# A change to a kernel

A Trainium2 kernel in raw Bass. Each change is traced through the code before it is run; then its result is given, and at the end why.

## The inputs

From the reference program:

~~~python
kernel_name = 'mk_gnn_preln_d1_gnn_r8_eb6b12'
_drawn_inputs = setup_inputs
def setup_inputs(seed: int=0):
    np.random.seed(seed)
    _w = jnp.asarray
    def _rec_inputs():
        import jax
        import jax.numpy as jnp
        _gk = jax.random.key(seed)
        x = -0.0003713 + 1 * jax.random.normal(jax.random.fold_in(_gk, 1), (12500, 128), jnp.float32)
        src = jax.random.randint(jax.random.fold_in(_gk, 2), (400000,), 0, 12500, jnp.int32)
        dst = jnp.minimum((12500 * jax.random.uniform(jax.random.fold_in(_gk, 3), (400000,)) ** 2.0).astype(jnp.int32), 99999)
        _o = jnp.argsort(dst, stable=True)
        src = src[_o]
        dst = dst[_o]
        edge_attr_64 = -8.16379e-05 + 0.999858 * jax.random.normal(jax.random.fold_in(_gk, 12), (400000, 64), jnp.float32)
        return (x, src, dst, edge_attr_64)
    x, src, dst, edge_attr_64 = _rec_inputs()
    def _L0_gnn_setup():
        import jax, jax.numpy as jnp
        import numpy as np
        N_NODES = 12500
        N_EDGES = 200000
        NDIM_IN = 128
        EDIMS = 64
        NDIM_OUT = 128
        NUM_HEADS = 4
        HEAD_DIM = NDIM_OUT // NUM_HEADS
        key = jax.random.key(seed)
        ks = jax.random.split(key, 10)
        in_dim = NDIM_IN + EDIMS
        b1 = float(np.sqrt(6.0 / (in_dim + NDIM_OUT)))
        b2 = float(np.sqrt(6.0 / (NDIM_OUT + NDIM_OUT)))
        bav = float(np.sqrt(6.0 / (NUM_HEADS + HEAD_DIM)))
        return {'nfeats': jax.random.normal(ks[0], (N_NODES, NDIM_IN), dtype=jnp.float32), 'efeats': jax.random.normal(ks[1], (N_EDGES, EDIMS), dtype=jnp.float32), 'src': jax.random.randint(ks[2], (N_EDGES,), 0, N_NODES, dtype=jnp.int32), 'dst': jax.random.randint(ks[3], (N_EDGES,), 0, N_NODES, dtype=jnp.int32), 'W_proj_w': jax.random.uniform(ks[4], (NDIM_OUT, in_dim), jnp.float32, -b1, b1), 'W_proj_b': jnp.zeros((NDIM_OUT,), jnp.float32), 'attn_vec': jax.random.uniform(ks[5], (NUM_HEADS, HEAD_DIM), jnp.float32, -bav, bav), 'W_out_w': jax.random.uniform(ks[6], (NDIM_OUT, NDIM_OUT), jnp.float32, -b2, b2), 'W_out_b': jnp.zeros((NDIM_OUT,), jnp.float32), 'ln_gamma': jnp.ones((NDIM_OUT,), jnp.float32), 'ln_beta': jnp.zeros((NDIM_OUT,), jnp.float32)}
    _L0_gnn_all = _L0_gnn_setup()
    _L0_gnn_in = {k: v for k, v in _L0_gnn_all.items() if k in ('W_proj_w', 'W_proj_b', 'attn_vec', 'W_out_w', 'W_out_b', 'ln_gamma', 'ln_beta')}
    del _L0_gnn_all
    return {'x': x, 'src': src, 'dst': dst, 'edge_attr_64': edge_attr_64, 'L0_gnn_W_proj_w': _L0_gnn_in['W_proj_w'], 'L0_gnn_W_proj_b': _L0_gnn_in['W_proj_b'], 'L0_gnn_attn_vec': _L0_gnn_in['attn_vec'], 'L0_gnn_W_out_w': _L0_gnn_in['W_out_w'], 'L0_gnn_W_out_b': _L0_gnn_in['W_out_b'], 'L0_gnn_ln_gamma': _L0_gnn_in['ln_gamma'], 'L0_gnn_ln_beta': _L0_gnn_in['ln_beta']}
def setup_inputs(seed=0):
    import zlib
    import numpy as np
    out = dict(_drawn_inputs(seed))
    spreads = {'L0_gnn_W_proj_b': (0.0, 0.1),
     'L0_gnn_W_out_b': (0.0, 0.1),
     'L0_gnn_ln_gamma': (1.0, 0.2),
     'L0_gnn_ln_beta': (0.0, 0.1)}
    factors = {}
    for name, (base, spread) in spreads.items():
        noise = np.random.default_rng([zlib.crc32(name.encode()), seed]).standard_normal(out[name].shape)
        drawn = base * np.exp(spread * noise) if base else spread * noise
        out[name] = jnp.asarray(drawn.astype(out[name].dtype))
    for name, factor in factors.items():
        out[name] = (out[name] * factor).astype(out[name].dtype)
    return out
~~~

## The kernel

This version passes the check below. Parts that the changes do not touch are left out, as marked.

~~~python
from contextlib import ExitStack
import concourse.bass as bass
from concourse import mybir
P = 128
HEADS = 4
D = 128
ED = 64
HD = D // HEADS
TW = D + HEADS
UW = TW + 1
TILES = 25
GH = HEADS * TILES
SE = TILES * P
CT = 3
CHUNKS = -(-TILES // CT)
LAG = 6
BIG = 1.0e30
EPS = 1e-5
UNROLL = 4
GRP = 4
ALU = mybir.AluOpType
ACT = mybir.ActivationFunctionType
F32 = mybir.dt.float32
# ... lines 24 to 38 stand in the diff
    LEFT = range(2 + TURNS * UNROLL, NS)
    with ExitStack() as ctx:
        def sb(name, shape, dt=F32):
# ... lines 42 to 49 stand in the diff
        agg_ps = ps[2:5]
        lt_ps, pw_ps, sm_ps = ps[5], ps[6], ps[7]
        UC = max((BLK + 1) * UW, NC * TW)
        U = sb("U", [P, UC])
        h = sb("h", [P, NC * D])
        WK = max(2 * TILES * UW + 2 * SE, 4 * SE + 1, NC * D)
        work = sb("work", [P, WK])
        G = [work[:, q * TILES * UW:(q + 1) * TILES * UW].rearrange("p (t w) -> p t w", w=UW) for q in range(2)]
        ef_sb = [work[0:ED, 2 * TILES * UW + q * SE:2 * TILES * UW + (q + 1) * SE] for q in range(2)]
        ncrel_all = sb("ncrel_all", [P, TILES, NS])
# ... lines 60 to 80 left out
        hot = sb("hot", [1, P])
        dr = sb("dr", [1, HEADS])
        dr2 = sb("dr2", [1, HEADS])
# ... lines 84 to 91 stand in the diff
        wx = sb("wx", [P, TW])
        we = sb("we", [ED, TW])
        wnat = sb("wnat", [P, D + ED])
        ablk = sb("ablk", [P, HEADS])
        bcol = sb("bcol", [P, 1])
        bwide = sb("bwide", [P, P])
        ones = sb("ones", [P, P])
        bias = sb("bias", [P, TW])
        wo = sb("wo", [P, D])
# ... lines 101 to 114 stand in the diff
        boffs = sb("boffs", [P, TILES], I32)
        base = sb("base", [P, TILES])
        ids_flat = ncrel_all[:].rearrange("p t s -> p (t s)")
        LB = BLK * HEADS
# ... lines 119 to 122 left out
        rowi = sb("rowi", [P, BLK], I32)
        s_w = sem("s_w")
        s_blk = sem("s_blk")
# ... lines 126 to 142 stand in the diff
        s_z = sem("s_z")
        s_u0 = sem("s_u0")
        s_meta = [sem(f"s_meta{q}") for q in range(2)]
# ... lines 146 to 170 left out
        s_agg = sem("s_agg")
        s_acc = sem("s_acc")
# ... lines 173 to 232 stand in the diff
                    sp.wait_ge(s_add, (s - 1) * CHUNKS)
                    settle(sp)
# ... lines 235 to 243 left out
                if peel and s == 0:
                    sp.wait_ge(s_boff, 16)
                settle(sp)
                sp.dma_start(boff[q][:], boff_dram[bass.ds(s, 1), :]).then_inc(s_off[q], 16)
                if not peel or s >= 2:
                    sp.wait_ge(s_r, (s - 1) * 5)
                    settle(sp)
# ... lines 251 to 259 stand in the diff
            for s in LEFT:
# ... lines 261 to 279 stand in the diff
            pool.wait_ge(s_const, 1)
            pool.affine_select(out=ident[:], in_=ones[:], compare_op=ALU.is_equal, fill=0.0, base=0,
                               pattern=[[-1, P]], channel_multiplier=1).then_inc(s_const, 1)
            pool.affine_select(out=tri[:], in_=ones[:], compare_op=ALU.is_gt, fill=0.0, base=0,
# ... lines 284 to 290 stand in the diff
                    if not isinstance(s, int) or s >= 2:
                        pool.wait_ge(s_agg, (s - 2) * TILES + chunk_tiles(c)[-1] + 1)
# ... lines 293 to 299 left out
            with nc.Fori(0, TURNS, engines=(pool.engine,), hint_back_edge=True) as k:
                for j in range(UNROLL):
                    gathers(k * UNROLL + 2 + j, j % 2, k * (UNROLL // 2) + 1 + j // 2)
            for s in LEFT:
# ... lines 304 to 362 stand in the diff
                peel = isinstance(s, int)
                if c == 0:
# ... lines 365 to 367 left out
                bank = e_ps[(q * CHUNKS + c) % 2]
                for i, t in enumerate(chunk_tiles(c)):
                    mm = pe.matmul(bank[:, i * TW:(i + 1) * TW], ef_sb[q][:, t * P:(t + 1) * P], we[:],
                                   start=True, stop=True)
                mm.then_inc(s_e, 1)
            def attention(u, step):
                if step == 0:
# ... lines 375 to 377 left out
                    pe.transpose(lt_ps[0:GH, 0:P], lc[:], ident[:]).then_inc(s_lt, 1)
# ... lines 379 to 438 left out
            for s in LEFT:
                period(s, s % 2, s // 2, more=s + 1 < NS)
            period(NS, NS % 2, 0, new=False, more=False)
# ... lines 442 to 531 stand in the diff
            dve.wait_ge(s_u0, 2)
            def add_chunk(s, q, turn, c):
# ... lines 534 to 537 left out
                dve.tensor_tensor(rows, rows,
                                  e_ps[(q * CHUNKS + c) % 2][:, 0:len(ts) * TW].rearrange("p (t w) -> p t w", w=TW),
                                  ALU.add).then_inc(s_add, 1)
            def node_ids(s, q):
# ... lines 542 to 545 left out
                dve.tensor_tensor(started[:], cur, before, ALU.not_equal).then_inc(s_id, 1)
                if not peel or s >= 2:
                    dve.wait_ge(s_agg, (s - 1) * TILES)
# ... lines 549 to 664 left out
            def period(s, q, turn, offs, new=True, att=True, old=True, cur=True):
                if old and offs is None:
                    offs = offsets(q, turn - 1)
                for c in range(CHUNKS):
# ... lines 669 to 699 left out
                        node_ids(s, q)
                    if new and c == 6:
                        cuts(s, q, turn)
                return offs
            period(0, 0, 0, None, att=False, old=False, cur=False)
            period(1, 1, 0, None, old=False)
            with nc.Fori(0, TURNS, engines=(dve.engine,), hint_back_edge=True) as k:
                for j in range(UNROLL):
                    offs = period(k * UNROLL + 2 + j, j % 2, k * (UNROLL // 2) + 1 + j // 2, offs if j else None)
            for i, s in enumerate(LEFT):
                offs = period(s, s % 2, s // 2, offs if i else None)
# ... lines 711 to 716 stand in the diff
            dve.tensor_scalar(den3, ub[:, :, D:TW], 1.0 / BIG, None, ALU.max).then_inc(s_n, 1)
            dve.tensor_scalar(empty[:], ub[:, :, D], 0.0, float(4 * N), ALU.is_equal, ALU.mult).then_inc(s_n, 1)
            dve.wait_ge(s_n, 2)
            dve.reciprocal(rden[:], den[:]).then_inc(s_n, 1)
            dve.tensor_tensor(rowf[:], empty[:], ub[:, :, UW - 1], ALU.add).then_inc(s_n, 1)
            dve.wait_ge(s_n, 4)
            dve.tensor_copy(rowi[:], rowf[:]).then_inc(s_n, 1)
            dve.wait_ge(s_n, 5)
            for b in range(BLK):
# ... lines 726 to 777 stand in the diff
                    act.wait_ge(s_sel, (s - 1) * CHUNKS)
                    act.wait_ge(s_r, (s - 1) * 5)
                act.copy(ncrel[q][:], ncrel_all[:, :, bass.ds(s, 1)].rearrange("p t o -> p (t o)")).then_inc(s_ncr, 1)
            def select(v, q, cc):
# ... lines 782 to 788 left out
                for i, t in enumerate(ts):
                    act.activation(dist[par][:, i, :], iota[:], ACT.Abs, bias=ncrel[q][:, t:t + 1]).then_inc(s_dist, 1)
# ... lines 791 to 794 left out
                act.activation(sel[cc % 3][:, 0:len(ts), :], dist[par][:, 0:len(ts), :], ACT.Relu,
                               bias=1.0, scale=-1.0).then_inc(s_sel, 1)
# ... lines 797 to 823 left out
            with nc.Fori(0, TURNS, engines=(act.engine,), hint_back_edge=True) as k:
                for j in range(UNROLL):
                    period(k * UNROLL + 2 + j, j % 2)
            for s in LEFT:
# ... lines 828 to 846 stand in the diff
    ns = E // SE
    padded = np.pad(dst, 1, constant_values=-1)
    t = lambda a: a.reshape(ns, TILES, P).transpose(0, 2, 1)
    meta = np.concatenate([t(src), t(dst), t(padded[:E])], axis=2)
    after = lambda n, k: padded[k::n][:E // n, None]
# ... lines 852 to 856 left out
    named = dict(x=x, meta=meta, seg=seg, dq=dq, ef=ef, w_nat=W_proj_w, w_t=W_proj_w.T, b_proj=row(W_proj_b),
                 attn=attn_vec, wo_t=W_out_w.T, b_out=row(W_out_b), gamma=row(ln_gamma), beta=row(ln_beta))
    return {f"in_{k}": np.ascontiguousarray(v) for k, v in named.items()}
def kernel(**inputs):
# ... lines 861 to 863 left out
    ins = {k.replace("L0_gnn_", ""): np.asarray(v) for k, v in inputs.items()}
# ... lines 865 to 870 left out
~~~

## The check

Each version is built for the chip and then run in the instruction-level simulator with its race detector on. The run must end, and the outputs must be finite and agree with the reference within bounds. A version can fail by a data race, a semaphore race, a deadlock, NaN or inf, wrong values, a read of memory that it has not written, or a refusal by the build. The simulator fills memory that was never written with NaN and refuses most reads of bytes that still belong to an earlier tile.

## Change 1, to the kernel above

~~~diff
--- before.py
+++ after.py
@@ -24,15 +24,13 @@
 I32 = mybir.dt.int32
 def chunk_tiles(c):
     return range(c * CT, min(c * CT + CT, TILES))
-def node_rows(n):
-    return max(p for p in range(1, P + 1) if n % p == 0)
 def gnn_layer(nc, x, meta, seg, dq, ef, w_nat, w_t, b_proj, attn, wo_t, b_out, gamma, beta, out):
     N = x.shape[0]
     NS = meta.shape[0]
-    NP = node_rows(N)
-    NC = N // NP
-    assert 3 + UNROLL <= NS <= P and NC % GRP == 0
-    NG = NC // GRP
+    NC = -(-N // P)
+    FULL = N // P
+    assert 3 + UNROLL <= NS <= P and NC > GRP
+    NG = -(-NC // GRP)
     BLK = -(-min(N, NS * SE) // P)
     NT = NS * TILES
     TURNS = (NS - 3) // UNROLL
@@ -42,8 +40,8 @@
             return ctx.enter_context(nc.sbuf_tensor(name, shape, dt))
         def sem(name):
             return ctx.enter_context(nc.semaphore(name))
-        table = nc.dram_tensor("table_dram", (N, TW), F32, kind="Internal").ap()
-        neigh = nc.dram_tensor("neigh_dram", (N, D), F32, kind="Internal").ap()
+        table = nc.dram_tensor("table_dram", (NC * P, TW), F32, kind="Internal").ap()
+        neigh = nc.dram_tensor("neigh_dram", (NC * P, D), F32, kind="Internal").ap()
         boff_dram = nc.dram_tensor("boff_dram", (NS, TILES), I32, kind="Internal").ap()
         ps = [ctx.enter_context(nc.psum_tensor(f"ps{i}", [P, 512], F32)) for i in range(8)]
         e_ps = ps[0:2]
@@ -84,8 +82,9 @@
         rr = sb("rr", [1, HEADS])
         r1 = sb("r1", [1, HEADS])
         fac = sb("fac", [P, HEADS])
-        dist = [sb(f"dist{i}", [P, CT, 2 * P]) for i in range(2)]
-        sel = [sb(f"sel{i}", [P, CT, 2 * P]) for i in range(3)]
+        selmem = sb("selmem", [P, 5 * CT * 2 * P])
+        mats = [selmem[:, i * CT * 2 * P:(i + 1) * CT * 2 * P].rearrange("p (t n) -> p t n", n=2 * P) for i in range(5)]
+        dist, sel = mats[0:2], mats[2:5]
         ident = sb("ident", [P, P])
         tri = sb("tri", [P, P])
         iota = sb("iota", [P, 2 * P])
@@ -101,14 +100,15 @@
         bo = sb("bo", [1, D])
         gam = sb("gam", [P, D])
         bet = sb("bet", [P, D])
-        stats = sb("stats", [P, GRP, 6])
+        stats = sb("stats", [P, 2, GRP, 6])
         mv = sb("mv", [P, NC, 2])
         sd = sb("sd", [P, NC])
         rstd = sb("rstd", [P, NC])
         nmr = sb("nmr", [P, NC])
+        eps = sb("eps", [P, 1])
         colT = [sb(f"colT{i}", [P, GRP * P]) for i in range(2)]
-        act_o = [sel[i][:].rearrange("p t n -> p (t n)")[:, 0:GRP * D] for i in range(2)]
-        res = [dist[i][:].rearrange("p t n -> p (t n)")[:, 0:GRP * D] for i in range(2)]
+        act_o = [selmem[:, i * GRP * D:(i + 1) * GRP * D] for i in range(4)]
+        res = [selmem[:, i * GRP * D:(i + 1) * GRP * D] for i in range(4, 7)]
         off = sb("off", [P, 1])
         cst = sb("cst", [P, TILES], I32)
         bint = sb("bint", [P, TILES], I32)
@@ -126,17 +126,22 @@
         s_pass = {e: sem(f"s_pass{i}") for i, e in enumerate(
             (nc.sync.engine, nc.gpsimd.engine, nc.tensor.engine, nc.vector.engine))}
         s_const = sem("s_const")
-        s_x = sem("s_x")
         s_dq = sem("s_dq")
-        s_a = sem("s_a")
+        s_wc = sem("s_wc")
         s_aw = sem("s_aw")
+        s_h0 = sem("s_h0")
+        s_st = sem("s_st")
+        s_sq = sem("s_sq")
+        s_nm = sem("s_nm")
         s_ac = sem("s_ac")
         s_hT = sem("s_hT")
         s_hTc = sem("s_hTc")
         s_hp = sem("s_hp")
         s_tab = sem("s_tab")
         s_tout = sem("s_tout")
+        s_first = sem("s_first")
         s_seg = sem("s_seg")
+        s_rel = sem("s_rel")
         s_segt = sem("s_segt")
         s_segc = sem("s_segc")
         s_boff = sem("s_boff")
@@ -173,60 +178,59 @@
         s_usc = sem("s_usc")
         s_n = sem("s_n")
         s_nb = sem("s_nb")
-        s_sca = sem("s_sca")
-        s_zin = sem("s_zin")
-        s_y = sem("s_y")
+        s_w0 = sem("s_w0")
+        s_xd = sem("s_xd")
+        s_sca = [sem(f"s_sca{i}") for i in range(4)]
+        s_zin = [sem(f"s_zin{i}") for i in range(4)]
         s_yT = sem("s_yT")
         s_yTc = sem("s_yTc")
         s_o = sem("s_o")
         s_re = sem("s_re")
-        s_dv = sem("s_dv")
-        s_sq = sem("s_sq")
+        s_dst = sem("s_dst")
+        s_dsq = sem("s_dsq")
+        s_dnm = sem("s_dnm")
+        s_norm = sem("s_norm")
         s_res = sem("s_res")
-        s_out = [sem(f"s_out{i}") for i in range(2)]
+        s_out = [sem(f"s_out{i}") for i in range(3)]
         block = ctx.enter_context(nc.Block())
-        x_cols = x.rearrange("(p c) d -> p (c d)", c=NC)
-        out_cols = out.rearrange("(p c) d -> p (c d)", c=NC)
-        XL = 5 if NC % 5 == 0 and (NC // 5) % GRP == 0 else 1
-        XC = NC // XL
+        def cols_of(dram, c0, c1):
+            return dram[c0 * P:c1 * P, :].rearrange("(c p) d -> p c d", p=P)
+        def cols_in(sbuf, c0, c1, w=D):
+            return sbuf[:, c0 * w:c1 * w].rearrange("p (c d) -> p c d", d=w)
+        def group(g):
+            return g * GRP, min(GRP, NC - g * GRP)
+        x_cuts = [0] + list(range(GRP, NC - 4 * GRP, 5 * GRP)) + [NC]
+        x_piece = [max(i for i in range(len(x_cuts) - 1) if x_cuts[i] <= g * GRP) for g in range(NG)]
+        s_x = [sem(f"s_x{i}") for i in range(len(x_cuts) - 1)]
+        TP = 5
         WLOADS = 13
         dq_v = work[:, 0:SE + 1].bitcast(I32)
         st_v = work[:, SE + 1:2 * SE + 1]
         c_v = work[:, 2 * SE + 1:3 * SE + 1]
         nc_v = work[:, 3 * SE + 1:4 * SE + 1]
-        BPT = 512 // NS if NS >= 8 else 4
-        BT = min(BPT, 4)
+        BT = min(512 // NS, 4)
         NBT = -(-TILES // BT)
-        SB_STEPS = 9
+        SCAN_SLOT, BASE_SLOT, IDS_SLOT = 2, 5, 8
+        SLOTS = max(NG + 4, IDS_SLOT + NBT + 1)
+        def load_nodes(eng, dst, c0, c1, arrived):
+            if min(c1, FULL) > c0:
+                eng.dma_start(cols_in(dst, c0, min(c1, FULL)), cols_of(x, c0, min(c1, FULL))).then_inc(arrived, 16)
+            if c1 > FULL:
+                eng.dma_start(dst[0:N - FULL * P, FULL * D:NC * D], x[FULL * P:N, :]).then_inc(arrived, 16)
+        def count_nodes(c0, c1):
+            return (min(c1, FULL) > c0) + (c1 > FULL)
+        def scattered(g):
+            return sum(max(0, min(GRP, BLK - GRP * i)) for i in range(g % 4, g + 1, 4))
         def settle(eng):
             eng.sem_inc(s_pass[eng.engine], 1)
         @block.sync
         def _(sp):
-            for c in range(XL):
-                sp.dma_start(h[0:NP, c * XC * D:(c + 1) * XC * D],
-                             x_cols[:, c * XC * D:(c + 1) * XC * D]).then_inc(s_x, 16)
-                sp.wait_ge(s_x, 16 * (c + 1))
-                if c == 0:
-                    sp.dma_start(wnat[:], w_nat).then_inc(s_w, 16)
-                    sp.dma_start(wx[:, 0:D], w_t[0:D, :]).then_inc(s_w, 16)
-                    sp.dma_start(we[:, 0:D], w_t[D:D + ED, :]).then_inc(s_w, 16)
-                    sp.wait_ge(s_blk, 1)
-                    for i in range(HEADS):
-                        sp.dma_start(ablk[i * HD:(i + 1) * HD, i:i + 1],
-                                     attn[i:i + 1, :].rearrange("a d -> d a")).then_inc(s_w, 16)
-                    sp.dma_start(bcol[:], b_proj.rearrange("a d -> d a")).then_inc(s_w, 16)
-                    sp.dma_start(bias[:, 0:D], b_proj.to_broadcast([P, D])).then_inc(s_w, 16)
-                    sp.dma_start(wo[:], wo_t).then_inc(s_w, 16)
-                    sp.dma_start(bo[:], b_out).then_inc(s_w, 16)
-                    sp.dma_start(gam[:], gamma.to_broadcast([P, D])).then_inc(s_w, 16)
-                    sp.dma_start(bet[:], beta.to_broadcast([P, D])).then_inc(s_w, 16)
+            for i in range(len(x_cuts) - 1):
+                if x_cuts[i + 1] == NC:
+                    sp.wait_ge(s_h0, 1)
+                load_nodes(sp, h, x_cuts[i], x_cuts[i + 1], s_x[i])
+                if i == 0:
                     sp.dma_start(dq_v[0:NS, :], dq).then_inc(s_dq, 16)
-            sp.wait_ge(s_seg, 8)
-            sp.dma_start(boff_dram, boffs[0:NS, :]).then_inc(s_boff, 16)
-            sp.wait_ge(s_tab, NG)
-            sp.dma_start(table.rearrange("(p c) w -> p (c w)", c=NC), U[0:NP, 0:NC * TW]).then_inc(s_tout, 16)
-            sp.wait_ge(s_u0, 1)
-            sp.dma_start(neigh.rearrange("(p c) d -> p (c d)", c=NC), U[0:NP, 0:NC * D]).then_inc(s_z, 16)
             def loads(s, q):
                 peel = isinstance(s, int)
                 if not peel or s >= 2:
@@ -251,9 +255,17 @@
                     sp.wait_ge(s_cut, (s - 1) * 4)
                 settle(sp)
                 sp.dma_start(seg_sb[q][:], seg[bass.ds(s, 1)].rearrange("o r e -> (o r) e")).then_inc(s_seg_in[q], 16)
+            sp.wait_ge(s_seg, 6)
+            sp.dma_start(boff_dram, boffs[0:NS, :]).then_inc(s_boff, 16)
+            for g in range(0, NG, TP):
+                sp.wait_ge(s_tab, min(g + TP, NG))
+                c0, c1 = g * GRP, min((g + TP) * GRP, NC)
+                sp.dma_start(cols_of(table, c0, c1), cols_in(U, c0, c1, TW)).then_inc(s_tout, 16)
             sp.wait_ge(s_segt, 1 + NBT)
             loads(0, 0)
             loads(1, 1)
+            sp.wait_ge(s_u0, 1)
+            sp.dma_start(cols_of(neigh, 0, NC), cols_in(U, 0, NC)).then_inc(s_z, 16)
             with nc.Fori(0, TURNS, engines=(sp.engine,), hint_back_edge=True) as k:
                 for j in range(UNROLL):
                     loads(k * UNROLL + 2 + j, j % 2)
@@ -261,19 +273,29 @@
                 loads(s, s % 2)
             sp.wait_ge(s_agg, NT)
             sp.wait_ge(s_add, NS * CHUNKS)
-            sp.dma_start(work[0:NP, 0:NC * D], x_cols).then_inc(s_x, 16)
-            sp.wait_ge(s_sca, 16 * BLK)
-            for c in range(XL):
-                sp.dma_start(U[0:NP, c * XC * D:(c + 1) * XC * D],
-                             neigh.rearrange("(p c) d -> p (c d)", c=NC)[:, c * XC * D:(c + 1) * XC * D]
-                             ).then_inc(s_zin, 16)
-                sp.wait_ge(s_zin, 16 * (c + 1))
-            for g in range(NG):
-                sp.wait_ge(s_res, 3 * (g + 1))
-                sp.dma_start(out_cols[:, g * GRP * D:(g + 1) * GRP * D],
-                             res[g % 2][0:NP, :]).then_inc(s_out[g % 2], 16)
-            for i in range(2):
-                sp.wait_ge(s_out[i], 16 * ((NG + 1 - i) // 2))
+            load_nodes(sp, work, 0, FULL, s_xd)
+            if NC > FULL:
+                sp.wait_ge(s_w0, 1)
+                load_nodes(sp, work, FULL, NC, s_xd)
+            STORE_LAG = 6
+            for g in range(NG + STORE_LAG):
+                if g < NG:
+                    if g * GRP < BLK:
+                        sp.wait_ge(s_sca[g % 4], 16 * scattered(g))
+                    c0, k = group(g)
+                    sp.dma_start(cols_in(U, c0, c0 + k), cols_of(neigh, c0, c0 + k)).then_inc(s_zin[g % 4], 16)
+                if g >= STORE_LAG:
+                    j = g - STORE_LAG
+                    c0, k = group(j)
+                    sp.wait_ge(s_res, 3 * (j + 1))
+                    full = min(k, FULL - c0)
+                    if full > 0:
+                        sp.dma_start(cols_of(out, c0, c0 + full), cols_in(res[j % 3], 0, full)).then_inc(s_out[j % 3], 16)
+                    if full < k:
+                        sp.dma_start(out[FULL * P:N, :],
+                                     res[j % 3][0:N - FULL * P, full * D:k * D]).then_inc(s_out[j % 3], 16)
+            for i in range(3):
+                sp.wait_ge(s_out[i], 16 * sum(count_nodes(group(j)[0], sum(group(j))) for j in range(i, NG, 3)))
         @block.gpsimd
         def _(pool):
             pool.memset(ones[:], 1.0).then_inc(s_const, 1)
@@ -284,7 +306,14 @@
                                pattern=[[1, P]], channel_multiplier=-1).then_inc(s_const, 1)
             pool.iota(iota[:], pattern=[[1, 2 * P]], base=0, channel_multiplier=0,
                       allow_small_or_imprecise_dtypes=True).then_inc(s_const, 1)
-            pool.wait_ge(s_tout, 16)
+            pool.wait_ge(s_dq, 16)
+            pool.tensor_tensor(st_v[0:NS, :], dq_v[0:NS, 1:SE + 1], dq_v[0:NS, 0:SE], ALU.not_equal).then_inc(s_first, 1)
+            pool.wait_ge(s_seg, 7)
+            pool.tensor_tensor(nc_v[0:NS, :].rearrange("p (t e) -> p t e", e=P),
+                               base[0:NS, :].unsqueeze(2).to_broadcast([NS, TILES, P]),
+                               c_v[0:NS, :].rearrange("p (t e) -> p t e", e=P), ALU.subtract).then_inc(s_rel, 1)
+            pool.wait_ge(s_segt, 1 + NBT)
+            pool.wait_ge(s_tout, 16 * -(-NG // TP))
             def gathers(s, q, turn):
                 pool.wait_ge(s_meta[q], (turn + 1) * 16)
                 for c in range(CHUNKS):
@@ -304,59 +333,60 @@
                 gathers(s, s % 2, s // 2)
             pool.wait_ge(s_z, 16)
             for b in range(BLK):
+                g = b // GRP
+                if b % GRP == 0 and g >= 4:
+                    pool.wait_ge(s_sca[g % 4], 16 * scattered(g - 4))
                 pool.wait_ge(s_nb, b + 1)
                 pool.indirect_dma_start(neigh, bass.IndirectOffsetOnAxis(ap=rowi[:, b:b + 1], axis=0),
                                         U[:, b * UW:b * UW + D], None,
-                                        bounds_check=N - 1, oob_is_err=False).then_inc(s_sca, 16)
-            for c in range(XL):
-                pool.wait_ge(s_zin, 16 * (c + 1))
-                for g in range(c * XC // GRP, (c + 1) * XC // GRP):
-                    a, e = g * GRP * D, (g + 1) * GRP * D
-                    pool.tensor_tensor(h[0:NP, a:e], h[0:NP, a:e], U[0:NP, a:e], ALU.add).then_inc(s_y, 1)
+                                        bounds_check=N - 1, oob_is_err=False).then_inc(s_sca[g % 4], 16)
         @block.tensor
         def _(pe):
             pe.wait_ge(s_const, 4)
             pe.wait_ge(s_w, 16 * WLOADS)
             pe.matmul(ps[7][:, 0:HEADS], wnat[:, 0:D], ablk[:], start=True, stop=True)
             pe.matmul(ps[7][0:ED, 4:4 + HEADS], wnat[:, D:D + ED], ablk[:], start=True, stop=True)
-            pe.wait_ge(s_a, 2)
+            pe.wait_ge(s_wc, 2)
             pe.matmul(ps[7][:, 8:8 + HEADS], bwide[:], ablk[:], start=True, stop=True).then_inc(s_aw, 1)
-            def turn_group(g, src, ready, value, done, free, freed):
-                pe.wait_ge(ready, value)
+            def transposes(g):
+                c0, k = group(g)
+                pe.wait_ge(s_ac, g + 1)
                 if g >= 2:
-                    pe.wait_ge(free, freed)
-                for i in range(GRP):
-                    j = (g * GRP + i) * D
-                    mm = pe.transpose(ps[g % 2][:, i * NP:(i + 1) * NP], src[0:NP, j:j + D], ident[0:NP, 0:NP])
-                mm.then_inc(done, 1)
-            def rows_group(g):
+                    pe.wait_ge(s_hTc, g - 1)
+                for i in range(k):
+                    mm = pe.transpose(ps[g % 2][:, i * P:(i + 1) * P], h[:, (c0 + i) * D:(c0 + i + 1) * D], ident[:])
+                mm.then_inc(s_hT, 1)
+            def table_rows(g):
                 pe.wait_ge(s_hTc, g + 1)
                 if g == 0:
-                    pe.wait_ge(s_a, 5)
+                    pe.wait_ge(s_wc, 5)
                 if g >= 2:
                     pe.wait_ge(s_tab, g - 1)
-                for i in range(GRP):
+                for i in range(group(g)[1]):
                     bank = ps[2 + 2 * (g % 2) + i // 2]
-                    mm = pe.matmul(bank[0:NP, (i % 2) * TW:(i % 2) * TW + TW],
-                                   colT[g % 2][:, i * NP:(i + 1) * NP], wx[:], start=True, stop=True)
+                    mm = pe.matmul(bank[:, (i % 2) * TW:(i % 2) * TW + TW],
+                                   colT[g % 2][:, i * P:(i + 1) * P], wx[:], start=True, stop=True)
                 mm.then_inc(s_hp, 1)
-            for g in range(NG + 1):
-                if g < NG:
-                    turn_group(g, h, s_ac, g + 1, s_hT, s_hTc, g - 1)
-                if g >= 1:
-                    rows_group(g - 1)
-            pe.wait_ge(s_seg, 2)
-            pe.matmul(ps[6][0:NS, 0:1], tri[0:NS, 0:NS], c_v[0:NS, SE - 1:SE], start=True, stop=True).then_inc(s_segt, 1)
-            pe.wait_ge(s_seg, SB_STEPS)
-            for b in range(NBT):
-                if b >= 2:
-                    pe.wait_ge(s_segc, b - 1)
-                if b < 2:
-                    pe.wait_ge(s_hTc, NG)
-                for i, t in enumerate(range(b * BT, min(b * BT + BT, TILES))):
-                    mm = pe.transpose(ps[b % 2][:, i * NS:(i + 1) * NS], nc_v[0:NS, t * P:(t + 1) * P],
-                                      ident[0:NS, 0:NS])
-                mm.then_inc(s_segt, 1)
+            for sl in range(SLOTS):
+                if sl < NG:
+                    transposes(sl)
+                if 1 <= sl <= NG:
+                    table_rows(sl - 1)
+                if sl == SCAN_SLOT + 1:
+                    pe.wait_ge(s_seg, 1)
+                    pe.wait_ge(s_wc, 5)
+                    pe.matmul(ps[6][0:NS, 0:1], tri[0:NS, 0:NS], c_v[0:NS, SE - 1:SE], start=True,
+                              stop=True).then_inc(s_segt, 1)
+                b = sl - IDS_SLOT
+                if 0 <= b < NBT:
+                    if b == 0:
+                        pe.wait_ge(s_rel, 1)
+                    if b >= 2:
+                        pe.wait_ge(s_segc, b - 1)
+                    for i, t in enumerate(range(b * BT, min(b * BT + BT, TILES))):
+                        mm = pe.transpose(ps[6 + b % 2][:, i * NS:(i + 1) * NS], nc_v[0:NS, t * P:(t + 1) * P],
+                                          ident[0:NS, 0:NS])
+                    mm.then_inc(s_segt, 1)
             pe.wait_ge(s_segc, NBT)
             pe.wait_ge(s_tab, NG)
             def edge_part(s, q, turn, c):
@@ -442,90 +472,107 @@
             period(NS + 1, (NS + 1) % 2, 0, new=False, att=False, cur=False, more=False)
             for g in range(NG + 1):
                 if g < NG:
-                    turn_group(g, h, s_y, g + 1, s_yT, s_yTc, g - 1)
+                    c0, k = group(g)
+                    pe.wait_ge(s_zin[g % 4], 16 * (g // 4 + 1))
+                    if g >= 2:
+                        pe.wait_ge(s_yTc, g - 1)
+                    for i in range(k):
+                        yT, cols = ps[g % 2][:, i * P:(i + 1) * P], slice((c0 + i) * D, (c0 + i + 1) * D)
+                        pe.matmul(yT, h[:, cols], ident[:], start=True, stop=False)
+                        mm = pe.matmul(yT, U[:, cols], ident[:], start=False, stop=True)
+                    mm.then_inc(s_yT, 1)
                 if g >= 1:
                     j = g - 1
                     pe.wait_ge(s_yTc, j + 1)
                     if j >= 2:
                         pe.wait_ge(s_re, j - 1)
-                    for i in range(GRP):
-                        o = ps[2 + j % 2][0:NP, i * D:(i + 1) * D]
-                        pe.matmul(o, ones[0:1, 0:NP], bo[0:1, :], start=True, stop=False)
-                        mm = pe.matmul(o, colT[j % 2][:, i * NP:(i + 1) * NP], wo[:], start=False, stop=True)
+                    for i in range(group(j)[1]):
+                        o = ps[2 + j % 2][:, i * D:(i + 1) * D]
+                        pe.matmul(o, ones[0:1, :], bo[0:1, :], start=True, stop=False)
+                        mm = pe.matmul(o, colT[j % 2][:, i * P:(i + 1) * P], wo[:], start=False, stop=True)
                     mm.then_inc(s_o, 1)
         @block.vector
         def _(dve):
             dve.memset(ablk[:], 0.0).then_inc(s_blk, 1)
-            dve.wait_ge(s_w, 16 * WLOADS)
-            dve.wait_ge(s_const, 4)
-            dve.memset(rowi[:], 0).then_inc(s_a, 1)
-            dve.tensor_scalar(bwide[:], ones[:], bcol[:, 0:1], None, ALU.mult).then_inc(s_a, 1)
-            dve.wait_ge(s_aw, 1)
-            dve.tensor_copy(wx[:, D:TW], ps[7][:, 0:HEADS]).then_inc(s_a, 1)
-            dve.tensor_copy(we[:, D:TW], ps[7][0:ED, 4:4 + HEADS]).then_inc(s_a, 1)
-            dve.tensor_copy(bias[:, D:TW], ps[7][:, 8:8 + HEADS]).then_inc(s_a, 1)
-            dve.wait_ge(s_a, 5)
-            def moments(g, src, cols, chain, n0):
-                n = n0
-                for i in range(GRP):
-                    dve.bn_stats(stats[0:NP, i, :], src(i)).then_inc(chain, 1)
-                n += GRP
-                dve.wait_ge(chain, n)
-                for i in range(GRP):
-                    dve.bn_aggr(mv[0:NP, cols + i, :], stats[0:NP, i, :]).then_inc(chain, 1)
-                n += GRP
-                dve.wait_ge(chain, n)
-                dve.tensor_scalar(sd[0:NP, cols:cols + GRP], mv[0:NP, cols:cols + GRP, 1], EPS, None,
-                                  ALU.add).then_inc(chain, 1)
-                return n + 1
-            def inverse(cols, sq, value, chain, n):
-                dve.wait_ge(sq, value)
-                dve.reciprocal(rstd[0:NP, cols:cols + GRP], sd[0:NP, cols:cols + GRP]).then_inc(chain, 1)
-                dve.wait_ge(chain, n + 1)
-                dve.scalar_tensor_tensor(out=nmr[0:NP, cols:cols + GRP], in0=mv[0:NP, cols:cols + GRP, 0],
-                                         scalar=-1.0, in1=rstd[0:NP, cols:cols + GRP],
-                                         op0=ALU.mult, op1=ALU.mult).then_inc(chain, 1)
-                return n + 2
+            dve.memset(eps[:], EPS)
+            dve.memset(h[:, (NC - 1) * D:NC * D], 0.0).then_inc(s_h0, 1)
+            def weight_columns(step):
+                if step == 0:
+                    dve.wait_ge(s_w, 16 * WLOADS)
+                    dve.wait_ge(s_const, 4)
+                    dve.memset(rowi[:], 0).then_inc(s_wc, 1)
+                    dve.tensor_scalar(bwide[:], ones[:], bcol[:, 0:1], None, ALU.mult).then_inc(s_wc, 1)
+                if step == 1:
+                    dve.wait_ge(s_aw, 1)
+                    dve.tensor_copy(wx[:, D:TW], ps[7][:, 0:HEADS]).then_inc(s_wc, 1)
+                    dve.tensor_copy(we[:, D:TW], ps[7][0:ED, 4:4 + HEADS]).then_inc(s_wc, 1)
+                    dve.tensor_copy(bias[:, D:TW], ps[7][:, 8:8 + HEADS]).then_inc(s_wc, 1)
+                    dve.wait_ge(s_wc, 5)
+            def bn_stats(g, src, done):
+                for i in range(group(g)[1]):
+                    ins = dve.bn_stats(stats[:, g % 2, i, :], src[:, i * D:(i + 1) * D])
+                ins.then_inc(done, 1)
+            def bn_aggr(g, done):
+                c0, k = group(g)
+                dve.wait_ge(done, 2 * g + 1)
+                for i in range(k):
+                    ins = dve.bn_aggr(mv[:, c0 + i, :], stats[:, g % 2, i, :])
+                ins.then_inc(done, 1)
+            def inverse(g, sqrt_done, done):
+                c0, k = group(g)
+                dve.wait_ge(sqrt_done, g + 1)
+                dve.reciprocal(rstd[:, c0:c0 + k], sd[:, c0:c0 + k]).then_inc(done, 1)
+            def minus_mean(g, done):
+                c0, k = group(g)
+                dve.wait_ge(done, 2 * g + 1)
+                dve.scalar_tensor_tensor(out=nmr[:, c0:c0 + k], in0=mv[:, c0:c0 + k, 0], scalar=-1.0,
+                                         in1=rstd[:, c0:c0 + k], op0=ALU.mult, op1=ALU.mult).then_inc(done, 1)
             def store_rows(g):
                 dve.wait_ge(s_hp, g + 1)
-                for half in range(2):
-                    bank = ps[2 + 2 * (g % 2) + half]
-                    c0 = (g * GRP + 2 * half) * TW
+                c0, k = group(g)
+                for i in range(0, k, 2):
+                    n = min(2, k - i)
                     ins = dve.tensor_tensor(
-                        U[0:NP, c0:c0 + 2 * TW].rearrange("p (t w) -> p t w", w=TW),
-                        bank[0:NP, 0:2 * TW].rearrange("p (t w) -> p t w", w=TW),
-                        bias[0:NP, :].unsqueeze(1).to_broadcast([NP, 2, TW]), ALU.add)
+                        cols_in(U, c0 + i, c0 + i + n, TW),
+                        ps[2 + 2 * (g % 2) + i // 2][:, 0:n * TW].rearrange("p (t w) -> p t w", w=TW),
+                        bias[:].unsqueeze(1).to_broadcast([P, n, TW]), ALU.add)
                 ins.then_inc(s_tab, 1)
-            n = 5
-            for g in range(NG):
-                c0 = g * GRP
-                dve.wait_ge(s_x, 16 * (c0 // XC + 1))
-                n = moments(g, lambda i: h[0:NP, (c0 + i) * D:(c0 + i + 1) * D], c0, s_a, n)
-                n = inverse(c0, s_sq, g + 1, s_a, n)
-                if g >= 1:
-                    store_rows(g - 1)
-            store_rows(NG - 1)
-            STEPS_A = n
-            dve.wait_ge(s_dq, 16)
-            dve.tensor_tensor(st_v[0:NS, :], dq_v[0:NS, 1:SE + 1], dq_v[0:NS, 0:SE], ALU.not_equal).then_inc(s_seg, 1)
-            dve.wait_ge(s_seg, 1)
-            dve.tensor_tensor_scan(c_v[0:NS, :], st_v[0:NS, :], st_v[0:NS, :], 0.0, ALU.add, ALU.max).then_inc(s_seg, 1)
-            dve.wait_ge(s_segt, 1)
-            dve.tensor_copy(off[0:NS, :], ps[6][0:NS, 0:1]).then_inc(s_seg, 1)
-            dve.wait_ge(s_seg, 3)
-            dve.tensor_scalar(c_v[0:NS, :], c_v[0:NS, :], off[0:NS, 0:1], -1.0, ALU.add, ALU.add).then_inc(s_seg, 1)
-            dve.wait_ge(s_seg, 4)
-            dve.tensor_copy(cst[0:NS, :], c_v[0:NS, 0:SE:P]).then_inc(s_seg, 1)
-            dve.wait_ge(s_seg, 5)
-            dve.tensor_scalar(bint[0:NS, :], cst[0:NS, :], 7, None, ALU.logical_shift_right).then_inc(s_seg, 1)
-            dve.wait_ge(s_seg, 6)
-            dve.tensor_scalar(base[0:NS, :], bint[0:NS, :], float(P), None, ALU.mult).then_inc(s_seg, 1)
-            dve.tensor_scalar(boffs[0:NS, :], bint[0:NS, :], float(UW), None, ALU.mult).then_inc(s_seg, 1)
-            dve.wait_ge(s_seg, 8)
-            dve.tensor_tensor(nc_v[0:NS, :].rearrange("p (t e) -> p t e", e=P),
-                              base[0:NS, :].unsqueeze(2).to_broadcast([NS, TILES, P]),
-                              c_v[0:NS, :].rearrange("p (t e) -> p t e", e=P), ALU.subtract).then_inc(s_seg, 1)
-            dve.wait_ge(s_tout, 16)
+            def block_offsets():
+                dve.wait_ge(s_segt, 1)
+                dve.tensor_copy(off[0:NS, :], ps[6][0:NS, 0:1]).then_inc(s_seg, 1)
+                dve.wait_ge(s_seg, 2)
+                dve.tensor_scalar(base[0:NS, :], c_v[0:NS, 0:SE:P], off[0:NS, 0:1], -1.0, ALU.add, ALU.add).then_inc(s_seg, 1)
+                dve.wait_ge(s_seg, 3)
+                dve.tensor_copy(cst[0:NS, :], base[0:NS, :]).then_inc(s_seg, 1)
+                dve.wait_ge(s_seg, 4)
+                dve.tensor_scalar(bint[0:NS, :], cst[0:NS, :], 7, None, ALU.logical_shift_right).then_inc(s_seg, 1)
+                dve.wait_ge(s_seg, 5)
+                dve.tensor_scalar(base[0:NS, :], bint[0:NS, :], float(P), None, ALU.mult)
+                dve.tensor_scalar(boffs[0:NS, :], bint[0:NS, :], float(UW), None, ALU.mult).then_inc(s_seg, 1)
+                dve.wait_ge(s_seg, 6)
+                dve.tensor_scalar(base[0:NS, :], base[0:NS, :], off[0:NS, 0:1], 1.0, ALU.subtract, ALU.add).then_inc(s_seg, 1)
+            for sl in range(SLOTS):
+                if sl < NG:
+                    c0, k = group(sl)
+                    i = x_piece[sl]
+                    dve.wait_ge(s_x[i], 16 * count_nodes(x_cuts[i], x_cuts[i + 1]))
+                    bn_stats(sl, h[:, c0 * D:(c0 + k) * D], s_st)
+                if 1 <= sl <= NG:
+                    inverse(sl - 1, s_sq, s_nm)
+                if sl < NG:
+                    bn_aggr(sl, s_st)
+                if 1 <= sl <= NG:
+                    minus_mean(sl - 1, s_nm)
+                if sl in (0, 1):
+                    weight_columns(sl)
+                if 3 <= sl < NG + 3:
+                    store_rows(sl - 3)
+                if sl == SCAN_SLOT:
+                    dve.wait_ge(s_first, 1)
+                    dve.tensor_tensor_scan(c_v[0:NS, :], st_v[0:NS, :], st_v[0:NS, :], 0.0, ALU.add, ALU.max).then_inc(s_seg, 1)
+                if sl == BASE_SLOT:
+                    block_offsets()
+            dve.wait_ge(s_tout, 16 * -(-NG // TP))
             dve.memset(U[:], 0.0).then_inc(s_u0, 1)
             dve.memset(ext[:], -BIG).then_inc(s_u0, 1)
             dve.wait_ge(s_segt, 1 + NBT)
@@ -711,6 +758,9 @@
             offs = period(NS, NS % 2, NS // 2, offs, new=False)
             period(NS + 1, (NS + 1) % 2, (NS + 1) // 2, offs, new=False, att=False, cur=False)
             dve.wait_ge(s_acc, NT)
+            dve.wait_ge(s_agg, NT)
+            if NC > FULL:
+                dve.memset(work[:, FULL * D:NC * D], 0.0).then_inc(s_w0, 1)
             ub = U[:, 0:BLK * UW].rearrange("p (b w) -> p b w", w=UW)
             den3 = den[:].rearrange("p (b h) -> p b h", h=HEADS)
             rden3 = rden[:].rearrange("p (b h) -> p b h", h=HEADS)
@@ -726,52 +776,77 @@
                 num = ub[:, b, 0:D].rearrange("p (h d) -> p h d", h=HEADS)
                 dve.tensor_tensor(num, num, rden3[:, b, :].unsqueeze(2).to_broadcast([P, HEADS, HD]),
                                   ALU.mult).then_inc(s_nb, 1)
-            dve.wait_ge(s_x, 16 * (XL + 1))
-            n = 0
-            for g in range(NG):
-                c0 = g * GRP
-                dve.wait_ge(s_re, g + 1)
-                n = moments(g, lambda i: act_o[g % 2][0:NP, i * D:(i + 1) * D], c0, s_dv, n)
-                n = inverse(c0, s_sq, NG + g + 1, s_dv, n)
-                dve.wait_ge(s_dv, n)
-                if g >= 2:
-                    dve.wait_ge(s_out[g % 2], 16 * (g // 2))
-                for i in range(GRP):
-                    dve.tensor_scalar(act_o[g % 2][0:NP, i * D:(i + 1) * D], act_o[g % 2][0:NP, i * D:(i + 1) * D],
-                                      rstd[0:NP, c0 + i:c0 + i + 1], nmr[0:NP, c0 + i:c0 + i + 1],
-                                      ALU.mult, ALU.add).then_inc(s_dv, 1)
-                n += GRP
-                dve.wait_ge(s_dv, n)
-                r3 = res[g % 2][0:NP, :].rearrange("p (t d) -> p t d", d=D)
-                a3 = act_o[g % 2][0:NP, :].rearrange("p (t d) -> p t d", d=D)
-                dve.tensor_tensor(r3, a3, gam[0:NP, :].unsqueeze(1).to_broadcast([NP, GRP, D]), ALU.mult).then_inc(s_res, 1)
-                dve.wait_ge(s_res, 3 * g + 1)
-                dve.tensor_tensor(r3, r3, bet[0:NP, :].unsqueeze(1).to_broadcast([NP, GRP, D]), ALU.add).then_inc(s_res, 1)
-                dve.wait_ge(s_res, 3 * g + 2)
-                dve.tensor_tensor(res[g % 2][0:NP, :], res[g % 2][0:NP, :],
-                                  work[0:NP, c0 * D:(c0 + GRP) * D], ALU.add).then_inc(s_res, 1)
+            for sl in range(NG + 3):
+                j = sl - 3
+                if j >= 0:
+                    c0, k = group(j)
+                    r, a = cols_in(res[j % 3], 0, k), cols_in(act_o[j % 4], 0, k)
+                if sl < NG:
+                    dve.wait_ge(s_re, sl + 1)
+                    bn_stats(sl, act_o[sl % 4], s_dst)
+                if j >= 0:
+                    dve.wait_ge(s_norm, j + 1)
+                    if j >= 3:
+                        dve.wait_ge(s_out[j % 3], 16 * (j // 3))
+                    dve.tensor_tensor(r, a, gam[:].unsqueeze(1).to_broadcast([P, k, D]), ALU.mult).then_inc(s_res, 1)
+                if 1 <= sl <= NG:
+                    inverse(sl - 1, s_dsq, s_dnm)
+                if j >= 0:
+                    dve.wait_ge(s_res, 3 * j + 1)
+                    dve.tensor_tensor(r, r, bet[:].unsqueeze(1).to_broadcast([P, k, D]), ALU.add).then_inc(s_res, 1)
+                if sl < NG:
+                    bn_aggr(sl, s_dst)
+                if 1 <= sl <= NG:
+                    minus_mean(sl - 1, s_dnm)
+                if j >= 0:
+                    dve.wait_ge(s_res, 3 * j + 2)
+                    if j == 0:
+                        dve.wait_ge(s_xd, 16 * (1 + (NC > FULL)))
+                    dve.tensor_tensor(r, r, cols_in(work, c0, c0 + k), ALU.add).then_inc(s_res, 1)
         @block.scalar
         def _(act):
-            per = 2 * GRP + 3
-            for g in range(NG):
-                c0 = g * GRP
-                act.wait_ge(s_a, 5 + per * g + 2 * GRP + 1)
-                act.sqrt(sd[0:NP, c0:c0 + GRP], sd[0:NP, c0:c0 + GRP]).then_inc(s_sq, 1)
-                act.wait_ge(s_a, 5 + per * (g + 1))
-                for i in range(GRP):
-                    col = h[0:NP, (c0 + i) * D:(c0 + i + 1) * D]
-                    ins = act.activation(col, col, ACT.Relu, bias=nmr[0:NP, c0 + i:c0 + i + 1],
-                                         scale=rstd[0:NP, c0 + i:c0 + i + 1])
-                ins.then_inc(s_ac, 1)
-                act.wait_ge(s_hT, g + 1)
-                if g >= 2:
-                    act.wait_ge(s_hp, g - 1)
-                act.copy(colT[g % 2][:, 0:GRP * NP], ps[g % 2][:, 0:GRP * NP]).then_inc(s_hTc, 1)
-            for b in range(NBT):
-                act.wait_ge(s_segt, b + 2)
-                t0, t1 = b * BT, min(b * BT + BT, TILES)
-                act.copy(ncrel_all[:, t0:t1, :],
-                         ps[b % 2][:, 0:(t1 - t0) * NS].rearrange("p (t s) -> p t s", s=NS)).then_inc(s_segc, 1)
+            act.dma_start(wnat[:], w_nat).then_inc(s_w, 16)
+            act.dma_start(wx[:, 0:D], w_t[0:D, :]).then_inc(s_w, 16)
+            act.dma_start(we[:, 0:D], w_t[D:D + ED, :]).then_inc(s_w, 16)
+            act.wait_ge(s_blk, 1)
+            for i in range(HEADS):
+                act.dma_start(ablk[i * HD:(i + 1) * HD, i:i + 1],
+                              attn[i:i + 1, :].rearrange("a d -> d a")).then_inc(s_w, 16)
+            act.dma_start(bcol[:], b_proj.rearrange("a d -> d a")).then_inc(s_w, 16)
+            act.dma_start(bias[:, 0:D], b_proj.to_broadcast([P, D])).then_inc(s_w, 16)
+            act.dma_start(wo[:], wo_t).then_inc(s_w, 16)
+            act.dma_start(bo[:], b_out).then_inc(s_w, 16)
+            act.dma_start(gam[:], gamma.to_broadcast([P, D])).then_inc(s_w, 16)
+            act.dma_start(bet[:], beta.to_broadcast([P, D])).then_inc(s_w, 16)
+            act.wait_ge(s_h0, 1)
+            def deviations(g, moments, done):
+                c0, k = group(g)
+                act.wait_ge(moments, 2 * g + 2)
+                act.activation(sd[:, c0:c0 + k], mv[:, c0:c0 + k, 1], ACT.Sqrt, bias=eps[:, 0:1]).then_inc(done, 1)
+            def columns(g, ready, done):
+                act.wait_ge(ready, g + 1)
+                n = group(g)[1] * P
+                act.copy(colT[g % 2][:, 0:n], ps[g % 2][:, 0:n]).then_inc(done, 1)
+            for sl in range(SLOTS):
+                if sl < NG:
+                    deviations(sl, s_st, s_sq)
+                if 1 <= sl <= NG:
+                    c0, k = group(sl - 1)
+                    act.wait_ge(s_nm, 2 * (sl - 1) + 2)
+                    for i in range(c0, c0 + k):
+                        col = h[:, i * D:(i + 1) * D]
+                        ins = act.activation(col, col, ACT.Relu, bias=nmr[:, i:i + 1], scale=rstd[:, i:i + 1])
+                    ins.then_inc(s_ac, 1)
+                if 2 <= sl < NG + 2:
+                    if sl >= 4:
+                        act.wait_ge(s_hp, sl - 3)
+                    columns(sl - 2, s_hT, s_hTc)
+                b = sl - IDS_SLOT - 1
+                if 0 <= b < NBT:
+                    act.wait_ge(s_segt, b + 2)
+                    t0, t1 = b * BT, min(b * BT + BT, TILES)
+                    act.copy(ncrel_all[:, t0:t1, :],
+                             ps[6 + b % 2][:, 0:(t1 - t0) * NS].rearrange("p (t s) -> p t s", s=NS)).then_inc(s_segc, 1)
             act.wait_ge(s_segc, NBT)
             def ids_of(s, q):
                 if not isinstance(s, int) or s >= 2:
@@ -828,19 +903,29 @@
                 period(s, s % 2)
             period(NS, NS % 2, new=False)
             period(NS + 1, (NS + 1) % 2, new=False, att=False, cur=False)
-            perd = 3 * GRP + 3
-            for g in range(NG):
-                c0 = g * GRP
-                act.wait_ge(s_yT, g + 1)
-                if g >= 2:
-                    act.wait_ge(s_o, g - 1)
-                act.copy(colT[g % 2][:, 0:GRP * NP], ps[g % 2][:, 0:GRP * NP]).then_inc(s_yTc, 1)
-                act.wait_ge(s_o, g + 1)
-                if g >= 2:
-                    act.wait_ge(s_res, 3 * (g - 1) - 2)
-                act.activation(act_o[g % 2][0:NP, :], ps[2 + g % 2][0:NP, 0:GRP * D], ACT.Relu).then_inc(s_re, 1)
-                act.wait_ge(s_dv, perd * g + 2 * GRP + 1)
-                act.sqrt(sd[0:NP, c0:c0 + GRP], sd[0:NP, c0:c0 + GRP]).then_inc(s_sq, 1)
+            for sl in range(NG + 3):
+                if sl < NG:
+                    if sl >= 2:
+                        act.wait_ge(s_o, sl - 1)
+                    columns(sl, s_yT, s_yTc)
+                if 1 <= sl <= NG:
+                    j = sl - 1
+                    act.wait_ge(s_o, j + 1)
+                    if j >= 4:
+                        act.wait_ge(s_res, 3 * (j - 4) + 1)
+                    act.activation(act_o[j % 4][:, 0:group(j)[1] * D], ps[2 + j % 2][:, 0:group(j)[1] * D],
+                                   ACT.Relu).then_inc(s_re, 1)
+                if 2 <= sl < NG + 2:
+                    deviations(sl - 2, s_dst, s_dsq)
+                if sl >= 3:
+                    j = sl - 3
+                    c0, k = group(j)
+                    act.wait_ge(s_dnm, 2 * j + 2)
+                    for i in range(k):
+                        col = act_o[j % 4][:, i * D:(i + 1) * D]
+                        ins = act.activation(col, col, ACT.Identity, bias=nmr[:, c0 + i:c0 + i + 1],
+                                             scale=rstd[:, c0 + i:c0 + i + 1])
+                    ins.then_inc(s_norm, 1)
 def arrange(x, src, dst, edge_attr_64, W_proj_w, W_proj_b, attn_vec, W_out_w, W_out_b, ln_gamma, ln_beta):
     import numpy as np
     E = src.shape[0]
~~~

### Trace

1. Hunks in order.
   - Sizes: N=12500 gives NC=98, FULL=97 (84 rows left over), NG=25 (last group k=2), NS=125, BLK=98.
   - `table`/`neigh` padded to 12544 rows. `dist`/`sel` become slices of `selmem`; `act_o` ×4, `res` ×3, `stats` doubled, `eps` new.
   - New semaphores: `s_wc, s_h0, s_st, s_sq, s_nm, s_first, s_rel, s_w0, s_xd, s_dst, s_dsq, s_dnm, s_norm`, lists `s_x`, `s_sca[4]`, `s_zin[4]`, `s_out[3]`.
   - SP: x in pieces, table in five stores, neigh zeroing after `loads(1, 1)`, new final load/store loop.
   - Pool: segment starts and nc_v; scatter on four semaphores; residual add removed.
   - PE: slotted prologue, banks 6/7 for ids, h+U summed in PSUM.
   - DVE and ACT: slotted layer norms; weight DMAs on ACT's queue.

2. Space. h shrinks from 12800 to 12544 floats and work stays at 13050 (2·25·133+2·3200). selmem is 3840 floats, as five separate buffers were; `res` ends at 3584. Growth is about 100 bytes of `stats` and `eps`.

3. Does h get fully written? `x_cuts` = [0,4,24,44,64,98]. The last piece waits `s_h0`, then issues blocks 64..96 and the 84-row rest, 32 on `s_x[4]`; `count_nodes(64, 98)`=2, so DVE waits for 32. Rows 84..127 of block 97 are zero from `dve.memset(h[...], 0.0)`, giving finite rstd through `eps`. `eps` is set before that memset on the in-order Vector queue, and ACT waits `s_h0`. Closed.

4. Prologue, deadlock question. The 13 ACT DMAs match WLOADS. DVE slot 0: `s_st`=2, `s_wc`=2; PE then raises `s_aw`. DVE slot 1: `inverse(0)` needs `s_sq`≥1 from ACT slot 0; `weight_columns(1)` brings `s_wc` to 5. ACT slot 1 sets `s_ac`=1, PE transposes group 0, ACT slot 2 copies, PE slot 1 emits `s_hp`=1, DVE slot 3 stores. PE slot 3 needs `s_tab`≥1, from DVE slot 3. The scan (DVE slot 2) precedes the PE matmul (slot 3), which precedes `block_offsets` (slot 5). Last trip: DVE slot 27 stores group 24, `s_tab`=25. No cycle appears.

5. Stats reuse. `bn_stats(2)` overwrites half 0 after `bn_aggr(1)` waited `s_st`≥3, and ACT reads mv, not stats. colT: ACT at slot 4 waits `s_hp`≥1 before overwriting group 0's half. Closed.

6. Segment arithmetic. `s_seg`: scan 1, off 2, base 3, cst 4, bint 5, boffs 6, base 7. SP's wait for 6 covers boffs; Pool's wait for 7 covers base = P·bint − off + 1, so base − c_v equals the former expression. Bank 6 is reused for ids only after `s_rel`, which follows the read of off; bank 7 after `s_wc`≥5. NBT=7, and gathers and loads wait `s_segt`≥8 before overwriting work. Sound.

7. Neigh zeroing reads U while DVE later accumulates. The DVE wait on `s_z`, if any, is in left-out lines. The move behind `loads(0)` and `loads(1)` adds no wait on DVE work in printed lines, so only the issue time moves.

8. Final x load. Tail memset at work columns 12416..12543 follows `dve.wait_ge(s_agg, NT)`; SP waits `s_w0`; DVE waits `s_xd`≥32 = 2·16. Closed.

9. Can the group-g load of neigh precede scatters that write its rows? Destinations are sorted, so distinct rank r has node id ≥ r. Rows 512g..512g+511 come only from blocks of groups ≤ g. SP waits each `s_sca[g % 4]` in turn, so all of those have landed. In U, load g ends at column 512(g+1), while the next unscattered block starts at 532(g+1). Addresses are disjoint, though the indirect write names all of `neigh`; exact tracking is needed to see it.

10. `s_sca` counts. Pool waits for `scattered(g - 4)` before issuing group g, so `s_sca[0]` reaches 64 purely from group 0 before group 4 adds to it. Unambiguous. `s_out`: store j follows `s_res`≥3(j+1), and DVE waited for store j−3 before that; the last group makes two stores on `s_out[0]`, total 160 as summed. Unambiguous.

11. `s_zin`: the same question. SP runs `sp.dma_start(cols_in(U, ...), ...).then_inc(s_zin[g % 4], 16)`; PE runs `pe.wait_ge(s_zin[g % 4], 16 * (g // 4 + 1))`. Trips g=0..5 have no `s_res` wait because STORE_LAG=6. Load 0 increments `s_zin[0]`. Trip 4 waits only `s_sca[0]`≥128, which Pool's scatters raise independent of load 0, then issues load 4 on `s_zin[0]`.

12. Does anything else order load 0 before load 4? The old `sp.wait_ge(s_zin, 16 * (c + 1))` after each load is removed. Pool's group 4 waits on `s_sca` and `s_nb`; `s_nb` comes from DVE normalisation, which does not wait on `s_zin`. In trips 4 to 6 no `s_res` wait comes before load g, so load g−4 may still be outstanding. In those trips loads g−4 and g can be in flight together on one semaphore.

13. The Trainium skill's DMA page says completion on an issuing engine is not FIFO, and that two DMAs in flight sharing one semaphore let a wait pass early, since each engine adds its own +1. PE's wait for 16 can thus be met by parts of load 0 and load 4, and it would read stale U.

14. Remaining final phase. yT groups complete one at a time in a bank, so each later start does not disturb an open sum. `act_o[j % 4]` reuse waits `s_res`≥3(j−4)+1, after DVE's gam multiply. DVE slot 3 needs `s_re`=4 (ACT slot 4) and `s_norm`=1 (ACT slot 3); ACT slot 5 needs `s_res`=1 (DVE slot 3). No cycle.

15. Weighing. Prologue, counts and addresses close. The definite hole is `s_zin[g % 4]`: four semaphores against a run-ahead of six, with no wait for load g before load g+4 for g = 0, 1 and 2. A semaphore race is the expected first report; a checker that treats one queue's completions as ordered would miss it. A whole-tensor view of `neigh` would report a data race instead, which is less likely.

Verdict before the run: it fails with a semaphore race (chance of passing: 36 in 100).

### Result

The version was refused by the build.

~~~text
AssertionError: tensor_tensor on nc.gpsimd: not_equal with in0 dt.int32, in1 dt.int32 and out dt.float32 has no Pool-engine datapath: with a floating-point out the Pool engine runs only pow, or add, subtract and mult on floating-point inputs (neuron-cc: NCC_IBIR766 "the Pool engine only supports pow/add/subtract/mult for float TensorTensor", or NCC_IXCG966 / NCC_IXCG083 when in0 is a 32- or 64-bit integer); use nc.vector.tensor_tensor
  line 954, in kernel: gnn_layer(nc, *args, out)
  line 299, in gnn_layer: @block.gpsimd
  line 310, in _: pool.tensor_tensor(st_v[0:NS, :], dq_v[0:NS, 1:SE + 1], dq_v[0:NS, 0:SE], ALU.not_equal).then_inc(s_first, 1)
~~~

## Trying a fix

The build refuses `pool.tensor_tensor(st_v[0:NS, :], ...)`. `dq_v` is the `I32` bitcast of `work`, so both inputs are int32, while `st_v` is a float32 slice and the operation is `ALU.not_equal`. The message gives the Pool engine, for a floating-point output, only pow, or add, subtract and mult on floating-point inputs. The change moved this comparison there from the Vector engine, which ran the same operands. A repair has to produce the same starts after the `dq` load and before `tensor_tensor_scan`. Slot `SCAN_SLOT` on the Vector engine is the place, since the scan is the only printed reader of `st_v`; `s_dq` then guards the comparison and `s_first` still guards the scan. The other Pool `tensor_tensor`, which writes `nc_v`, subtracts float32 operands and can stay.

~~~diff
--- before.py
+++ after.py
@@ -307,6 +307,4 @@
             pool.iota(iota[:], pattern=[[1, 2 * P]], base=0, channel_multiplier=0,
                       allow_small_or_imprecise_dtypes=True).then_inc(s_const, 1)
-            pool.wait_ge(s_dq, 16)
-            pool.tensor_tensor(st_v[0:NS, :], dq_v[0:NS, 1:SE + 1], dq_v[0:NS, 0:SE], ALU.not_equal).then_inc(s_first, 1)
             pool.wait_ge(s_seg, 7)
             pool.tensor_tensor(nc_v[0:NS, :].rearrange("p (t e) -> p t e", e=P),
@@ -569,4 +567,6 @@
                     store_rows(sl - 3)
                 if sl == SCAN_SLOT:
+                    dve.wait_ge(s_dq, 16)
+                    dve.tensor_tensor(st_v[0:NS, :], dq_v[0:NS, 1:SE + 1], dq_v[0:NS, 0:SE], ALU.not_equal).then_inc(s_first, 1)
                     dve.wait_ge(s_first, 1)
                     dve.tensor_tensor_scan(c_v[0:NS, :], st_v[0:NS, :], st_v[0:NS, :], 0.0, ALU.add, ALU.max).then_inc(s_seg, 1)
~~~

The Vector engine again runs the comparison it ran before the change. `s_first` still reaches 1, no count of `s_seg` moves, and no space is added. SP issues the `dq` load without waiting for the Vector engine, so no cycle forms. The refusal stopped the build before any simulation, so the overlap of loads g and g+4 on `s_zin[g % 4]` from steps 11 to 13 is untested and may well show now as a semaphore race. That weighs heavily against a pass. Chance of passing: 27 in 100.

The patched version failed with a data race.

~~~text
RaceCondition: Single-core race (core 0)
WRITE(U) without proper synchronization with prior op READ(U) that updates s_z to 16, but this WRITE only waited on s_z >= 0. The prior op is SDMA packets on HWDGE queue of SP (qSPDynamicHW) engines 0,1,2,3,4,5,6,7,8,9,10,11,12,13,14,15 (#17 on engine 0).
Prior Instruction I-91 :  SP DMACopy wait:S[s_u0]>=1 out=[dt.float32@neigh_dram_set:[[128, 128], [16384, 98], [1, 128]]] in=[dt.float32@U_set:[[13167, 128], [128, 98], [1, 128]]] queue=qSPDynamicHW mode=Copy oob_is_err=True cce_op=AluOpType.bypass single_packet=False ant_dge_precooked=True  update:S[s_z]+=16
Current Instruction I-4973 : DVE TensorTensor out=[dt.float32@U_set:R[DVE_tmp_4976][[13167, 128], [1, 128]]] in=[dt.float32@U_set:R[DVE_tmp_4976][[13167, 128], [1, 128]], dt.float32@fac_set:[[4, 128], [1, 4], [0, 32]]] op=AluOpType.mult  update:S[s_usc]++1
~~~

### A second try, on top of the first

The first fault is gone: the build passed, and a fault it hid now shows. SP's `neigh` zeroing store (I-91) reads `U` and adds 16 to `s_z`; the Vector multiply by `fac` (I-4973) writes `U` having waited on `s_z` for 0. Before the change that store stood ahead of `loads(0, 0)`; likely the arrival of later loads on the same rings then implied its reads were over. The change moved it behind `loads(1, 1)`, which removes that order; step 7 took the move as harmless. The Vector engine must wait for `s_z` at 16 before touching `U` again: directly after the `s_u0` wait keeps the move. Steps 11 to 13 found the same slip on `s_zin[g % 4]`: SP lacks a wait for load g-4 before load g.

~~~diff
--- before.py
+++ after.py
@@ -284,4 +284,6 @@
                         sp.wait_ge(s_sca[g % 4], 16 * scattered(g))
                     c0, k = group(g)
+                    if g >= 4:
+                        sp.wait_ge(s_zin[g % 4], 16 * (g // 4))
                     sp.dma_start(cols_in(U, c0, c0 + k), cols_of(neigh, c0, c0 + k)).then_inc(s_zin[g % 4], 16)
                 if g >= STORE_LAG:
@@ -578,4 +580,5 @@
             dve.wait_ge(s_segt, 1 + NBT)
             dve.wait_ge(s_u0, 2)
+            dve.wait_ge(s_z, 16)
             def add_chunk(s, q, turn, c):
                 ts = chunk_tiles(c)
~~~

SP issues the zeroing store after `s_u0` reaches 1, which the Vector engine has already raised; a cycle would need a left-out wait in the first two `loads`, and none is likely. The `s_zin` wait for 16 * (g // 4) counts only loads already issued, and load g's increments now follow those that PE's earlier wait counts. Left-out lines and the indirect scatter beside loads of `neigh`, from step 9, remain the risk. Chance of passing: 62 in 100.

The patched version passed the check.

The pass confirms that the comparison builds on the Vector engine and that with the two added waits in place nothing is reported (not run on a chip). It is a cure. The `s_zin` wait was not tested alone, so no run shows its need, which rests on steps 11 to 13. It is not the same slip as the race on `U`, as the second try has it: that race is a write not ordered after a DMA's read, while this is a count that two loads in flight can fill together. The `s_z` wait also holds period 0 behind the zeroing store; before `period(1, 1, 0, None, old=False)` would likely do. The second try guessed at left-out lines for the former order and the first two `loads`.

## Why change 1 failed

The deciding rule is the builder's, given in its message: the Pool datapath limits the operator and both input dtypes once the output is floating-point. No schedule or count is involved. Before the change, the engine choice protected the line: the same operands and operator ran on `dve`.

The second fault has its own rule. A DMA's read of `U` must be over before another engine overwrites `U`. Within one ring, a later packet's write comes after an earlier packet's read, so a wait for loads issued after the zeroing store can imply that its reads are done. Nothing carries that over to loads issued before it. With the store behind both peeled loads, their arrival says nothing about it, and the first write of `U` needs another order, such as a wait for the store's own completion count.

On a chip. The build refuses this version, so no program exists and nothing reaches a chip.

The trace in hindsight. No step checked the legality of the moved compare. Step 1 noted it only as "Pool: segment starts and nc_v", and step 6 began at the scan and checked arithmetic and `s_seg` values. The assumption was that Pool takes what Vector took, so step 15's "Prologue, counts and addresses close" claimed too much for the prologue. `bitcast(I32)` beside the default `dt=F32` was the printed sign to look at.

Step 1 lists `s_sq` as a new semaphore, but it was there before and only its line moved; nothing turns on it. Step 7's conclusion that only the issue time moves was wrong, and the first try's run showed it. The step asked whether the move adds a wait; the question was whether it takes an order away.

Steps 11 to 13 named a further fault, loads g and g+4 on one `s_zin[g % 4]` for g = 0, 1 and 2, and their reasoning holds on the printed lines. The patched version makes SP wait for load g-4 first, which puts load g's increments after those that PE's earlier wait counts. No run got as far as reporting that fault: the build refused the first version and the race on `U` stopped the second. The error was in ranking it as the first report, since the build comes before any simulation.

To carry over. When a change moves a `tensor_tensor` from Vector to Pool, read the operator and the dtype of both inputs and the output, following `bitcast` views and defaults, before tracing semaphores. With a floating-point output a `tensor_tensor` on Pool runs only pow, or add, subtract and mult on floating-point inputs, so a comparison is refused whatever its inputs. When a change moves a DMA later in its queue, look for writers of its source that were ordered only through DMAs behind it. Where no such order is left after the move, give them a wait on its own semaphore.
